# A change to a kernel

A Trainium2 kernel in raw Bass. Each change is traced through the code before it is run; then its result is given, and at the end why.

## The inputs

From the reference program:

~~~python
kernel_name = 'mk_conv_preact_d4_conv_nchw64_r2_d1e8b8'
~~~

The reference program's inputs, by name, type and shape:

~~~text
x: float32 [32, 32, 32, 32]
L0_conv_Wg: float32 [32, 8]
L0_conv_bg: float32 [8]
L0_conv_Wexp: float32 [8, 32, 32, 3, 3]
L0_conv_bexp: float32 [8, 32]
L1_conv_w_route: float32 [4, 32]
L1_conv_b_route: float32 [4]
L1_conv_w_experts: float32 [4, 32, 32, 3, 3]
L2_conv_codebook: float32 [512, 32]
L3_conv_w_grid: float32 [18, 32]
L3_conv_b_grid: float32 [18]
L3_conv_w_conv: float32 [32, 32, 3, 3]
~~~

## The kernel

This version passes the check below. Parts that the changes do not touch are left out, as marked.

~~~python
from contextlib import ExitStack
import numpy as np
import concourse.bass as bass
from concourse import mybir
ALU = mybir.AluOpType
ACT = mybir.ActivationFunctionType
AX = mybir.AxisListType
F32 = mybir.dt.float32
U32 = mybir.dt.uint32
BF16 = mybir.dt.bfloat16
F16 = mybir.dt.float16
B, C, H, W = 32, 32, 32, 32
PIX = H * W
IMG = 4
GROUPS = B // IMG
P = IMG * C
PS = 8
NV = H // PS + 1
PATCHES = NV * NV
WIN = PS + 2
G0 = NV * PS + 2
WROW = WIN * WIN
CUT = PS * WIN
E0 = 8
ROWN = NV * PS * PS
E1 = 4
G1 = W + 2
TAPS = 9
BLK = 4
NBLK = W // BLK
XB = 4
KC = NBLK // XB
XW = BLK + 1
SET = IMG
HALVES = 2
HELD = 4
TURNED = 3
DENSE = 3
STRUNG = HALVES * DENSE
FETCHED = TAPS - STRUNG
TENTS = 3
SPREADS = 4
FETCHES = 3
SHIFT = 14
ZCUTS = 2
CORNERS = 4
TX = W + 2
TY = H + 1
FLATS = 4
EIGHTH = W // 4
CODES = 512
CCH = CODES // 128
TILES = PIX // 128
CHUNKS = TILES
TC = TAPS * C
PARTK = TC // 3
EPS = 1e-5
EXPERT = 3 * C * 3 * C
PICK = EXPERT // 2
ITEMS = PATCHES * IMG
SLICES = 3
XS = IMG * NV * CUT
SLICE = XS + IMG * NV * 3 * C
KEPT = 4
SLICED = 16 * (3 * IMG + 1)
GROUP_TILES = 32
SCORE_HALVES = 20
WHOLE = float(3 << 22)
FAR = 35.0
MIDDLE = FAR * (NBLK - 1) / 2 + (H + 1) / 2
PARTS = 3
INPUTS = ["x", "Wg", "bg", "Wexp", "bexp", "w_route", "b_route", "w_mix", "codebook", "codebook_t",
          "w_grid", "b_grid", "w_conv", "ident", "gate_of", "ones",
          "code_at", "first_rank", "grid", "row_at", "column_at"]
def build(nc, A):
    ctx = ExitStack()
    with ctx:
        def sb(name, shape, dt=F32):
            return ctx.enter_context(nc.sbuf_tensor(name, shape, dt))
        def bank(name):
            return ctx.enter_context(nc.psum_tensor(name, [128, 512], F32))
        def sem(name):
            return ctx.enter_context(nc.semaphore(name))
# ... lines 84 to 90 left out
        bg = sb("bg_sb", [ITEMS, E0])
        wmix = sb("wmix", [3 * C, E1, 3 * C])
        wroute = sb("wroute", [128, IMG, E1])
        broute = sb("broute", [128, E1])
        cb2 = sb("cb2", [128, CODES])
        negone = sb("negone", [C, 1])
# ... lines 97 to 113 left out
        w0 = [a[0:3 * C, XS:].rearrange("p (n i d o) -> p n i d o", i=IMG, d=3, o=C) for a in slices]
        win = arena[:, 0:PATCHES * WROW].rearrange("p (n s) -> p n s", s=WROW)
        pairs = sb("pairs", [128, IMG, EIGHTH, 2, C])
        zrow = arena[0:96, PICK:PICK + ZCUTS * 128].rearrange("p (m n) -> p m n", m=ZCUTS)
        raw = arena[:, 2 * SLICE:].rearrange("p (k i n) -> p k i n", k=KC, i=IMG)
        wsum = sb("wsum", [128, PATCHES])
        feat = sb("feat", [ITEMS, C])
        feat_t = sb("feat_t", [C, ITEMS])
# ... lines 122 to 124 left out
        first_expert = sb("first_expert", [IMG * NV, NV, 2], U32)
        rt_t = sb("rt_t", [2 * E0, PATCHES, IMG])
        gb = sb("gb", [128, 2, PATCHES])
        yc_sb = sb("yc", [128, NV * ROWN])
        yc = yc_sb[:]
        yb = arena[:, SLICE:SLICE + NV * ROWN]
        xp1 = sb("xp1", [128, G1 * G1])
        sm1 = sb("sm1", [128, 4, IMG, E1])
        mix = sb("mix", [3 * C, IMG, 3 * C])
        xn2_sb = sb("xn2", [128, PIX + W])
        xn2 = xn2_sb[:, 0:PIX]
# ... lines 136 to 162 left out
        tent = sb("tent", [128, TENTS, KC, STRUNG, 128])
        xs1 = arena[0:3 * C, 2560:2560 + IMG * H * G1].rearrange("p (i n) -> p i n", i=IMG)
        picked = arena[0:ITEMS, 0:PICK]
        first_picked = [tent[:].rearrange("p u c d n -> p (u c d n)")[0:ITEMS, 0:PICK],
# ... lines 167 to 175 left out
        PO = PT[:, 384:512]
        PP = [P0, P1, P2, P3, P4]
        STRIPS = [P3, P5, P6]
        SCORES = [P0, P1]
        CELLS = [P2, P4]
        w_dram = nc.dram_tensor("picked_weights", [ITEMS, 2, PICK], F32).ap()
        win_dram = nc.dram_tensor("windows", [IMG, C * PATCHES, WROW], F32).ap()
        sum_dram = nc.dram_tensor("window_means", [IMG, C * PATCHES], F32).ap()
        y_dram = nc.dram_tensor("y_patches", [IMG, C * PATCHES, PS * PS], F32).ap()
        z_dram = [nc.dram_tensor(f"z_rows_{h}", [TILES * IMG, STRUNG * 128], F32).ap() for h in range(2)]
        pairs_dram = [nc.dram_tensor(f"row_pairs_{h}", [IMG * TY * TX, 2 * C], F32).ap() for h in range(2)]
# ... lines 187 to 210 left out
        exp_ready = sem("exp_ready")
        route_ready = sem("route_ready")
        route_t = sem("route_t")
        route_t_sb = sem("route_t_sb")
        gate_done = sem("gate_done")
        gate_ready = sem("gate_ready")
        conv0_done = sem("conv0_done")
        conv0_read = sem("conv0_read")
        yc_done = sem("yc_done")
        y_out = [sem(f"y_out{i}") for i in range(IMG)]
        y_in = sem("y_in")
        pooled = sem("pooled")
        xn1_ready = sem("xn1_ready")
        stacked = [sem(f"stacked{n}") for n in range(2)]
        rlog_ready = sem("rlog_ready")
        z_ready = sem("z_ready")
        ez_ready = sem("ez_ready")
        bd_ready = sem("bd_ready")
        conv1_done = sem("conv1_done")
        x2_ready = sem("x2_ready")
        xn2_ready = sem("xn2_ready")
        staged2 = sem("staged2")
        score_done = sem("score_done")
# ... lines 234 to 243 left out
        cells_t = sem("cells_t")
# ... lines 245 to 268 left out
        samp_turned = sem("samp_turned")
        samp_sb = sem("samp_sb")
        conv3_done = sem("conv3_done")
        result_sb = sem("result_sb")
        fin_ready = sem("fin_ready")
        stored = [sem(f"stored{h}") for h in range(2)]
        engines = ctx.enter_context(nc.Block())
        PLACE = {}
        reached = -SHIFT
        for name, many in (("row0", 5), ("row1", 5), ("row2", 5), ("row3", 5), ("y", 5), ("features", 1), ("pool", 4),
                           ("mix", 2), ("conv1", 1), ("norm2", 2), ("scores", SCORE_HALVES), ("spell", 1), ("pick", 1),
                           ("norm3", 2), ("rows", 2), ("near", 3)):
            PLACE[name] = (reached, reached + many)
            reached += many
        def halves_at(g, name, first=0, end=None):
            lo, hi = PLACE[name]
            base = HALVES * GROUP_TILES * (g - 1) + lo
            return range(max(base + first, 0), max(base + (hi - lo if end is None else end), 0))
        ALL = GROUPS * GROUP_TILES
        LEFT = HALVES * (ALL - GROUP_TILES) - SHIFT
        ON_POOL = {"features": (0,), "pool": (0,), "mix": (0,), "conv1": (0,), "norm2": (0,)}
        for name in ("scores", "spell", "pick", "norm3", "rows", "near"):
            ON_POOL[name] = (0, 1)
        def added_by_pool(J):
            if J >= LEFT:
                return False
            reached = (J + SHIFT) % (HALVES * GROUP_TILES) - SHIFT
            name = [name for name, (lo, hi) in PLACE.items() if lo <= reached < hi][0]
            return J % HALVES in ON_POOL.get(name, ())
        POOL_SUMS = [0]
        for J in range(HALVES * ALL):
            POOL_SUMS.append(POOL_SUMS[-1] + added_by_pool(J))
        def by_pool(J):
            return POOL_SUMS[J + 1]
        def by_dve(J):
            return J + 1 - POOL_SUMS[J + 1]
        def beside_score(t, i):
            n = IMG * t + i
            return SCORE_HALVES * n // (IMG * TILES), SCORE_HALVES * (n + 1) // (IMG * TILES)
        MOST = (NV - 1) * NV
        def root_at(g, n):
            if n == 0:
                return max(4 * g - 3, 0)
            return 4 * g + n + (1 if g < GROUPS - 1 else 0)
        @engines.sync
        def _(sp):
# ... lines 315 to 326 left out
            def store(b, h):
                sp.wait_ge(fin_ready, 2 * b + h + 1)
                sp.dma_start(A["out"][P * b:P * (b + 1), 512 * h:512 * (h + 1)],
                             fin[:, 512 * h:512 * (h + 1)]).then_inc(stored[h], 16)
            def spread_rows(N):
                if N >= ALL:
                    return
                b, n = divmod(N, GROUP_TILES)
                if n == 0:
                    sp.wait_ge(rows_out, 16 * (b + 1))
                if N >= SPREADS:
                    sp.wait_ge(tent_ready, N - SPREADS + 1)
                src = z_dram[b % 2]
                sp.dma_start(zs[:, N % SPREADS, :],
                             bass.AP(src.tensor, src.offset + STRUNG * 128 * n, [[0, 128], [1, STRUNG * 128]])
                             ).then_inc(spread_in[N % SPREADS], 16)
            def load_picture(b):
# ... lines 344 to 349 left out
                for q in range(XB):
                    for k in range(KC):
                        x = BLK * (XB * k + q) + 1
                        sp.dma_start(raw[H * q:H * (q + 1), k],
                                     bass.AP(src.tensor, src.offset + 2 * C * (IMG * TX + x),
                                             [[IMG * TX * 2 * C, H], [TX * 2 * C, IMG], [1, XW * 2 * C]])
                                     ).then_inc(picture_loaded[q], 16)
            def pair_top(b):
                dst = pairs_dram[b % 2]
                for i in range(IMG):
                    sp.dma_start(bass.AP(dst.tensor, dst.offset + 2 * C * (TX * i + 1) + C,
                                         [[EIGHTH * 2 * C, 4], [2 * C, EIGHTH], [1, C]]),
                                 pairs[0:4, i, :, 0]).then_inc(top_out[b % 2], 16)
            def half(J):
                N, d = divmod(J, HALVES)
                if d > 0:
                    return
                b, n = divmod(N, GROUP_TILES)
                spread_rows(N + SPREADS + 1)
                if n == 5 and b > 0:
                    store(b - 1, 1)
                if n == 21:
                    store(b, 0)
            def features_out(k):
                sp.wait_ge(wsum_ready, k + 1)
                sp.dma_start(sum_dram.rearrange("i (c n) -> (i c) n", c=C), wsum[:]).then_inc(wsum_out, 16)
            def features_in(k):
                sp.wait_ge(wsum_out, 16 * (k + 1))
                sp.dma_start(feat[:], sum_dram.rearrange("i (n c) -> n i c", c=C)).then_inc(feat_loaded, 16)
            def windows(k):
                sp.wait_ge(win_ready, k + 1)
                if k > 0:
                    sp.wait_ge(sliced[0], SLICED * 2 * k)
                    sp.wait_ge(sliced[1], SLICED * 2 * k)
                    sp.wait_ge(sliced[2], SLICED * k)
                for i in range(IMG):
                    sp.dma_start(win_dram[i].rearrange("(c n) s -> c (n s)", c=C),
                                 win[C * i:C * (i + 1)].rearrange("p n s -> p (n s)")).then_inc(win_out[i], 16)
            def store_weights(k, h):
                sp.wait_ge(w_picked[h], 16 * k)
                sp.dma_start(w_dram[:, h, :], picked).then_inc(w_out, 16)
            def stack_rows(g):
                sp.wait_ge(xn1_ready, g + 1)
                for i in range(IMG):
                    for dy in range(3):
                        sp.dma_start(xs1[C * dy:C * (dy + 1), i], xp1[C * i:C * (i + 1), G1 * dy:G1 * (dy + H)]
                                     ).then_inc(stacked[i // 2], 16)
            def load_slice(k, v):
                if v >= SLICES:
                    sp.wait_ge(conv0_done, NV * k + v - SLICES + 1)
                elif v == 0:
                    for i in range(IMG):
                        sp.wait_ge(win_out[i], 16 * (k + 1))
                    if k > 0:
                        sp.wait_ge(w_out, 16 * 2 * k)
                        sp.wait_ge(conv0_done, NV * k - 1)
                elif v == 2 and k > 0:
                    sp.wait_ge(rows_out, 16 * k)
                s = v % SLICES
                for i in range(IMG):
                    a = win_dram[i].rearrange("(p c) s -> c p s", c=C)[:, NV * v:NV * (v + 1)]
                    for dy in range(3):
                        sp.dma_start(xs0[s][C * dy:C * (dy + 1), i], a[:, :, dy * WIN:dy * WIN + CUT]
                                     ).then_inc(sliced[s], 16)
                if k > 0:
                    sp.dma_start(w0[s].rearrange("p n i d o -> p (n i) (d o)"),
                                 w_dram[IMG * NV * v:IMG * NV * (v + 1)].rearrange("n h (p w) -> (h p) n w", w=3 * C)
                                 ).then_inc(sliced[s], 16)
            def front(g):
                k = g + 1 if g + 1 < GROUPS else None
                def at(name, first=0, end=None):
                    for J in halves_at(g, name, first, end):
                        half(J)
                full = MOST * C // PATCHES
                def y_out_rows(part, rows, n0, n1):
                    sp.wait_ge(yc_done, NV * g + rows)
                    if part == 0 and g > 0:
                        sp.wait_ge(y_in, 16 * 2 * IMG * g)
                    for i in range(IMG):
                        sp.dma_start(y_dram[i].rearrange("(p c) s -> c p s", c=C)[:, n0:n1],
                                     yc[C * i:C * (i + 1), PS * PS * n0:PS * PS * n1].rearrange(
                                         "c (p s) -> c p s", s=PS * PS)).then_inc(y_out[i], 16)
                def y_in_rows(part, c0, c1):
                    for i in range(IMG):
                        sp.wait_ge(y_out[i], 16 * (2 * g + part + 1))
                        sp.dma_start(yb[C * i + c0:C * i + c1, :],
                                     y_dram[i].rearrange("(c n) s -> c (n s)", c=C)[c0:c1]).then_inc(y_in, 16)
                at("row0", 0, 3)
                if g > 0:
                    load_slice(g, 2)
                at("row0", 3)
                load_slice(g, SLICES)
                for v in range(1, NV - 1):
                    at(f"row{v}")
                    if v + SLICES < NV:
                        load_slice(g, v + SLICES)
                    if v == 2 and k:
                        features_out(k)
                y_out_rows(0, NV - 1, 0, MOST)
                if k:
                    features_in(k)
                y_in_rows(0, 0, full)
                y_out_rows(1, NV, MOST, PATCHES)
                at("y", 0, 2)
                y_in_rows(1, full, C)
                at("y", 2)
                if k:
                    windows(k)
                at("features")
                stack_rows(g)
                at("pool")
                at("mix")
                at("conv1")
                at("norm2")
                for t in range(TILES):
# ... lines 465 to 497 left out
        def _(pool):
            pool.wait_ge(zeroed, 1)
            for i in range(IMG):
                r = slice(C * i, C * (i + 1))
                pool.dma_start(wroute[r, i, :], A["w_route"]).then_inc(loaded_later, 16)
            pool.dma_start(wmix[:], A["w_mix"]).then_inc(loaded_later, 16)
            pool.dma_start(broute[:], A["b_route"].partition_broadcast(128)).then_inc(loaded_later, 16)
            pool.dma_start(cb2[0:C, :], A["codebook_t"]).then_inc(loaded_later, 16)
# ... lines 506 to 510 left out
            def pick_weights(k, h):
# ... lines 512 to 521 left out
                pool.indirect_dma_start(picked, None, A["Wexp"],
                                        bass.IndirectOffsetOnAxis(ap=expert[:, h:h + 1], axis=0)).then_inc(w_picked[h], 16)
            def pick_first(v):
                n = slice(IMG * NV * v, IMG * NV * (v + 1))
                if v == 0:
                    pool.wait_ge(expert_ready, 1)
                else:
                    pool.wait_ge(first_named, 16 * (NV - 1))
                for h in range(2):
                    at = expert[0:IMG * NV, h:h + 1] if v == 0 else first_expert[:, v, h:h + 1]
                    pool.indirect_dma_start(first_picked[h][n], None, A["Wexp"],
                                            bass.IndirectOffsetOnAxis(ap=at, axis=0)).then_inc(first_in[v], 16)
            grid0 = xp0[:].rearrange("p (h w) -> p h w", w=G0)
            def clear_edges(h):
                dst = pairs_dram[h]
                for x in (0, TX - 1):
                    pool.dma_start(bass.AP(dst.tensor, dst.offset + 2 * C * x,
                                           [[IMG * TX * 2 * C, TY], [TX * 2 * C, IMG], [1, 2 * C]]),
                                   fetched[0:TY, 0].rearrange("p k q c -> p (k q c)")[:, 0:IMG * 2 * C].rearrange(
                                       "p (i n) -> p i n", i=IMG)).then_inc(edges_out[h], 16)
                for y, a in ((0, 0), (TY - 1, 1)):
                    pool.dma_start(bass.AP(dst.tensor, dst.offset + 2 * C * (IMG * TX * y + 1) + C * a,
                                           [[2 * C, W], [TX * 2 * C, IMG], [1, C]]),
                                   fetched[0:W, 0].rearrange("p k q c -> p (k q c)")[:, 0:IMG * C].rearrange(
                                       "p (i n) -> p i n", i=IMG)).then_inc(edges_out[h], 16)
# ... lines 547 to 565 left out
            def windows(k):
                pool.wait_ge(xn0_ready, k + 1)
                if k > 0:
                    pool.wait_ge(conv0_done, NV * k)
                if k > 1:
                    for h in range(2):
                        pool.wait_ge(w_picked[h], 16 * (k - 1))
                for v in range(NV):
                    a = grid0[:, PS * v:PS * v + WIN, :]
                    m = pool.tensor_copy(win[:, NV * v:NV * (v + 1), :].rearrange("p n (r q) -> p n r q", q=WIN),
                                         bass.AP(a.tensor, a.offset, [a.ap[0], [PS, NV], [G0, WIN], [1, WIN]]))
                m.then_inc(win_ready, 1)
            def subtract(g):
                pool.wait_ge(columns_ready, g + 1)
                if g > 1:
                    pool.wait_ge(strip_read, HALVES * GROUP_TILES * (g - 1))
                shape = [128, IMG * TILES, STRUNG, XW]
                e = near[:, g % 2].rearrange("p i t d x -> p (i t) d x")
                v = pos[:, 0].rearrange("p i (t k) -> p (i t) k", k=TAPS)[:, :, 0:STRUNG].unsqueeze(3)
                pool.tensor_tensor(e, v.broadcast_to(shape),
                                   column_at[:].unsqueeze(1).unsqueeze(1).broadcast_to(shape), ALU.subtract
                                   ).then_inc(away_ready, 1)
            def add_columns(J):
                N, d = divmod(J, HALVES)
                y = strip[:, J % HELD]
                pool.wait_ge(strip_read, J + 1)
                pool.tensor_tensor(y[:, :, 0:2], y[:, :, 0:2], y[:, :, 2:4], ALU.add).then_inc(summing, 1)
                pool.wait_ge(summing, 2 * by_pool(J) - 1)
                pool.tensor_tensor(y[:, :, 0], y[:, :, 0], y[:, :, 4], ALU.add).then_inc(summing, 1)
                if N >= TURNED:
                    pool.wait_ge(samp_turned, N - TURNED + 1)
                pool.wait_ge(summing, 2 * by_pool(J))
                pool.tensor_tensor(samp[:, N % TURNED, PARTK * d:PARTK * (d + 1)], y[:, :, 0], y[:, :, 1], ALU.add
                                   ).then_inc(summed, 1)
            def half(J):
                N, d = divmod(J, HALVES)
                if d == 1:
                    fetch(N + FETCHES, 0)
                if J > 0 and added_by_pool(J - 1):
                    add_columns(J - 1)
                if d == 1:
                    fetch(N + FETCHES, 1)
                    fetch(N + FETCHES, 2)
# ... lines 609 to 615 left out
                def at(name, first=0, end=None):
                    for J in halves_at(g, name, first, end):
                        half(J)
# ... lines 619 to 643 left out
        def _(act):
            def load_x(k):
                if k >= KEPT:
                    act.wait_ge(fin_ready, 2 * (k - KEPT + 1))
                act.dma_start(kept[:, k % KEPT, :], A["x"][P * k:P * (k + 1), :]).then_inc(x_loaded[k % KEPT], 16)
            def root(g, n):
                act.wait_ge(var_ready, root_at(g, n) + 1)
                act.activation(sd[:], ve[:], ACT.Sqrt).then_inc(sd_ready, 1)
            def copy_result(k):
                t = k % TILES
                if t % 4 == 0 and k >= TILES:
                    act.wait_ge(stored[t // 4], 16 * (k // TILES))
                act.wait_ge(conv3_done, k + 1)
                act.copy(fin[:, 128 * t:128 * (t + 1)], PO).then_inc(result_sb, 1)
            def copy_samples(N):
                act.wait_ge(samp_turned, N + 1)
                act.copy(samp_t[:, N % SET], PT[0:PARTK, 0:384].rearrange("p (r n) -> p r n", r=3)).then_inc(samp_sb, 1)
# ... lines 661 to 674 left out
            def order_picture(b, i):
                if b >= GROUPS:
                    return
                if i == 0:
                    for q in range(XB):
                        act.wait_ge(picture_loaded[q], 16 * KC * (b + 1))
                if b > 1:
                    act.wait_ge(strip_done, HALVES * (GROUP_TILES * (b - 1) - IMG + i + 1))
                act.copy(picture[:, b % 2, i].rearrange("p k (c x) -> p k c x", c=C),
                         raw[:, :, i].rearrange("p k (x y c) -> p k y c x", x=XW, y=2)[:, :, 0]).then_inc(picture_ready, 1)
# ... lines 685 to 697 left out
            def store_first(v):
                n = slice(IMG * NV * v, IMG * NV * (v + 1))
                act.wait_ge(first_in[v], 16 * 2)
                for h in range(2):
                    act.dma_start(w_dram[n, h, :], first_picked[h][n]).then_inc(first_out[v], 16)
            def load_first(v):
                s = v % SLICES
                if v == 1:
                    for i in range(IMG):
                        act.wait_ge(win_out[i], 16)
                if v >= SLICES:
                    act.wait_ge(conv0_done, v - SLICES + 1)
                act.wait_ge(first_out[v], 16 * 2)
                act.dma_start(w0[s].rearrange("p n i d o -> p (n i) (d o)"),
                              w_dram[IMG * NV * v:IMG * NV * (v + 1)].rearrange("n h (p w) -> (h p) n w", w=3 * C)
                              ).then_inc(sliced[s], 16)
            def route(k):
                act.wait_ge(diff_ready, k + 1)
                act.activation(lg[:, 2], lg[:, 1], ACT.Exp).then_inc(exp_ready, 1)
            def front(g):
                k = g + 1 if g + 1 < GROUPS else None
                def at(name, first=0, end=None):
                    for J in halves_at(g, name, first, end):
                        half(J)
                if k and k >= KEPT:
                    load_x(k)
                at("row0", 0, 3)
                if k:
                    root(k, 0)
                at("row0", 3)
                for v in range(1, NV - 1):
                    at(f"row{v}")
                at("y")
                at("features")
                root(g, 1)
                at("pool", 0, 3)
                act.wait_ge(z_ready, g + 1)
                act.activation(sm1[:, 2], sm1[:, 1], ACT.Exp, scale=-1.0).then_inc(ez_ready, 1)
                at("pool", 3)
                at("mix")
                if k:
                    route(k)
                at("conv1")
                root(g, 2)
                act.wait_ge(xn2_ready, g + 1)
                def stage(t, i):
                    n = IMG * (TILES * g + t) + i
                    if n >= IMG:
                        act.wait_ge(score_done, n - IMG + 1)
                    act.copy(xs2[2 * C * (i % 2):2 * C * (i % 2) + C, i // 2, :], xn2[C * i:C * (i + 1), 128 * t:128 * (t + 1)]).then_inc(staged2, 1)
                def spell(t):
                    act.wait_ge(code_ready, TILES * g + t + 1)
                    if TILES * g + t > 0:
                        act.wait_ge(spelt_done, TILES * g + t)
                    for i in range(IMG):
                        m = act.activation(diag[:, i, :], ident_h[:], ACT.Copy, scale=code_f[:, t % 2, i:i + 1])
                    m.then_inc(diag_ready, 1)
                def copy_spelt(t):
                    act.wait_ge(spelt_done, TILES * g + t + 1)
                    if TILES * g + t > 0:
                        act.wait_ge(onehot_ready, TILES * g + t)
                    act.copy(spelt[:], P2[:, :]).then_inc(spelt_sb, 1)
                for i in range(IMG):
                    stage(0, i)
                at("norm2")
                for t in range(TILES):
                    for i in range(IMG):
                        if t < TILES - 1:
                            stage(t + 1, i)
                        at("scores", *beside_score(t, i))
                        if i == 0 and t > 0:
                            spell(t - 1)
                        if i == 1 and t > 0:
                            copy_spelt(t - 1)
# ... lines 772 to 791 left out
                for r in range(4):
                    act.dma_start(bass.AP(dst.tensor, dst.offset + 2 * C * (IMG * TX + EIGHTH * r + 1),
                                          [[IMG * TX * 2 * C, H], [TX * 2 * C, IMG], [1, EIGHTH * 2 * C]]),
                                  pairs[r:128:4].rearrange("p i n y c -> p i (n y c)")).then_inc(pairs_out[g % 2], 16)
# ... lines 796 to 835 left out
        def _(dve):
            def x_of(g):
                return kept[:, g % KEPT, :]
            def stat(src, h):
                dve.bn_stats(stats[:, h, :], src[:, h * 512:(h + 1) * 512])
            def norm(g, n, src, dst):
                for h in range(2):
                    if n == 0 or (n > 1 and h > 0):
                        stat(src, h)
                dve.drain()
                dve.bn_aggr(mv[:], stats[:])
                dve.drain()
                dve.tensor_scalar(ve[:], mv[:, 1:2], EPS, None, ALU.add).then_inc(var_ready, 1)
                dve.wait_ge(sd_ready, root_at(g, n) + 1)
                dve.reciprocal(nr[:, 0:1], sd[:])
                dve.drain()
                dve.tensor_tensor(nr[:, 1:2], ve[:], nr[:, 0:1], ALU.mult)
                dve.drain()
                dve.tensor_scalar(nr[:, 2:3], nr[:, 1:2], sd[:], 0.5, ALU.add, ALU.mult)
                dve.drain()
                dve.reciprocal(nr[:, 3:4], nr[:, 2:3])
                dve.drain()
                return dve.tensor_scalar(dst, src if len(dst.shape) == 2 else src.rearrange("p (h w) -> p h w", w=W),
                                         mv[:, 0:1], nr[:, 3:4], ALU.subtract, ALU.mult)
# ... lines 860 to 948 left out
            def add_x(b, h):
                dve.wait_ge(result_sb, TILES * b + 4 * (h + 1))
                c = slice(512 * h, 512 * (h + 1))
                dve.tensor_tensor(fin[:, c], fin[:, c], x_of(b)[:, c], ALU.add).then_inc(fin_ready, 1)
            grid0 = xp0[:].rearrange("p (h w) -> p h w", w=G0)
            def normalise(k):
                dve.wait_ge(x_loaded[k % KEPT], 16 * (k // KEPT + 1))
                if k > 0:
                    dve.wait_ge(win_ready, k)
                norm(k, 0, x_of(k), grid0[:, 1:H + 1, 1:W + 1]).then_inc(xn0_ready, 1)
            def features(k):
                dve.drain()
                a = xp0[:]
                dve.tensor_reduce(rowsum, bass.AP(a.tensor, a.offset, [a.ap[0], [G0, G0], [PS, NV], [1, WIN]]),
                                  AX.X, ALU.add)
                dve.drain()
                a = rowsum
                dve.tensor_reduce(wsum[:].rearrange("p (v h) -> p v h", h=NV),
                                  bass.AP(a.tensor, a.offset, [a.ap[0], [PS * NV, NV], [1, NV], [NV, WIN]]),
                                  AX.X, ALU.add)
                dve.drain()
                dve.tensor_scalar(wsum[:], wsum[:], 1.0 / (WIN * WIN), None, ALU.mult).then_inc(wsum_ready, 1)
            def copy_features(k):
                dve.wait_ge(feat_turned, k + 1)
                dve.tensor_copy(feat_t[:], P4[0:C, 128:128 + ITEMS]).then_inc(feat_sb, 1)
            def route(k):
                dve.wait_ge(logit_ready, k + 1)
                dve.tensor_tensor(lg[:, 0], P4[0:ITEMS, 0:E0], bg[:], ALU.add)
                dve.drain()
                dve.tensor_reduce(mx[:, 0:1], lg[:, 0], AX.X, ALU.max)
                dve.drain()
                dve.tensor_scalar(lg[:, 1], lg[:, 0], mx[:, 0:1], None, ALU.subtract).then_inc(diff_ready, 1)
                dve.scalar_tensor_tensor(out=lg[:, 3], in0=lg[:, 0], scalar=mx[:, 0:1], in1=rank[:],
                                         op0=ALU.is_equal, op1=ALU.mult)
                dve.drain()
                dve.tensor_reduce(mx[:, 1:2], lg[:, 3], AX.X, ALU.max)
                dve.drain()
                if k == 1:
                    for v in range(NV):
                        dve.wait_ge(first_in[v], 16 * 2)
                elif k > 1:
                    for h in range(2):
                        dve.wait_ge(w_picked[h], 16 * (k - 1))
                for h in range(2):
                    m = dve.tensor_scalar(expert[:, h:h + 1], mx[:, 1:2], -2.0, float(2 * E0 + h), ALU.mult, ALU.add)
                m.then_inc(expert_ready, 1)
                dve.tensor_scalar(lg[:, 4], lg[:, 3], mx[:, 1:2], None, ALU.is_equal)
            def gates(k):
                dve.wait_ge(exp_ready, k + 1)
                dve.tensor_reduce(mx[:, 2:3], lg[:, 2], AX.X, ALU.add)
                dve.drain()
                dve.reciprocal(mx[:, 3:4], mx[:, 2:3])
                dve.drain()
                dve.tensor_scalar(lg[:, 5], lg[:, 4], mx[:, 3:4], None, ALU.mult).then_inc(route_ready, 1)
            def copy_route(k):
                dve.wait_ge(route_t, k + 1)
                dve.tensor_copy(rt_t[:].rearrange("p n i -> p (n i)"), P4[0:2 * E0, 256:256 + ITEMS]).then_inc(route_t_sb, 1)
            def copy_gates(k):
                dve.wait_ge(gate_done, k + 1)
                dve.tensor_copy(gb[:].rearrange("p a n -> p (a n)"), P4[:, 384:384 + 2 * PATCHES]).then_inc(gate_ready, 1)
            def front(g):
                k = g + 1 if g + 1 < GROUPS else None
                xres = x_of(g)
                def at(name, first=0, end=None):
                    for J in halves_at(g, name, first, end):
                        half(J)
                def gate(v):
                    dve.wait_ge(conv0_done, NV * g + v + 1)
                    y = yc[:, v * ROWN:(v + 1) * ROWN].rearrange("p (n s) -> p n s", s=PS * PS)
                    n = slice(NV * v, NV * (v + 1))
                    shape = [128, NV, PS * PS]
                    dve.tensor_tensor(y, PP[v % 2][:, 0:ROWN].rearrange("p (n s) -> p n s", s=PS * PS),
                                      gb[:, 1, n].unsqueeze(2).broadcast_to(shape), ALU.add).then_inc(conv0_read, 1)
                    dve.drain()
                    dve.scalar_tensor_tensor(out=y, in0=y, scalar=0.0, in1=gb[:, 0, n].unsqueeze(2).broadcast_to(shape),
                                             op0=ALU.max, op1=ALU.mult).then_inc(yc_done, 1)
                dve.drain()
                for v in range(NV - 1):
# ... lines 1027 to 1030 left out
                    if v == 1 and k:
                        features(k)
                    at(f"row{v}", 3)
                gate(NV - 1)
                at("y")
                if k:
                    copy_features(k)
                at("features")
                dve.wait_ge(y_in, 16 * 2 * IMG * (g + 1))
                for v in range(H // PS):
                    x = xres[:, PS * W * v:PS * W * (v + 1)].rearrange("p (r h q) -> p r h q", r=PS, q=PS)
                    y = yb[:, ROWN * v:ROWN * v + PS * PS * (W // PS)].rearrange("p (h r q) -> p r h q", r=PS, q=PS)
                    dve.tensor_tensor(x, x, y, ALU.add)
                dve.drain()
                grid1 = xp1[:].rearrange("p (h w) -> p h w", w=G1)[:, 1:H + 1, 1:W + 1]
                if g > 0:
                    dve.wait_ge(conv1_done, 2 * g)
# ... lines 1048 to 1059 left out
                dve.wait_ge(rlog_ready, g + 1)
                dve.tensor_tensor(sm1[:, 1], P0[:, 0:IMG * E1].rearrange("p (i e) -> p i e", e=E1),
                                  broute[:].unsqueeze(1).broadcast_to([128, IMG, E1]), ALU.add).then_inc(z_ready, 1)
                at("pool", 3, 4)
                dve.wait_ge(ez_ready, g + 1)
# ... lines 1065 to 1067 left out
                dve.drain()
                for e in range(E1):
                    for i in range(IMG):
                        share = sm1[0:3 * C, 0, i, e:e + 1]
# ... lines 1072 to 1079 left out
                m.then_inc(bd_ready, 1)
                at("mix")
                if k:
                    route(k)
                def second_residual(h):
                    dve.wait_ge(conv1_done, 2 * g + h + 1)
                    x = xres[:, 512 * h:512 * (h + 1)]
                    dve.tensor_tensor(x, x, PP[1 + h][:, :], ALU.add).then_inc(x2_ready, 1)
                second_residual(0)
                if k:
                    gates(k)
                at("conv1")
                dve.drain()
                stat(xres, 0)
                second_residual(1)
                dve.drain()
                if g > 0:
                    dve.wait_ge(cells_t, FLATS * g)
                norm(g, 2, xres, xn2).then_inc(xn2_ready, 1)
                at("norm2")
                def unit(t, i):
                    n = IMG * (TILES * g + t) + i
                    dve.wait_ge(score_done, n + 1)
                    dve.max(top[:, i, :], SCORES[n % 2][:, :])
                    dve.drain()
                    dve.max_index(code[:, i, :], top[:, i, :], SCORES[n % 2][:, :]).then_inc(score_read, 1)
                def compare(t):
                    dve.wait_ge(spelt_sb, TILES * g + t + 1)
                    if TILES * g + t > 0:
                        dve.wait_ge(q_done, TILES * g + t)
                    for c in range(CCH):
                        m = dve.tensor_scalar(onehot[:, c, :], spelt[:], code_at[:, c:c + 1], None, ALU.is_equal)
                    m.then_inc(onehot_ready, 1)
                def residual(h):
                    c = slice(512 * h, 512 * (h + 1))
                    dve.wait_ge(q_done, TILES * g + 4 * (h + 1))
                    dve.tensor_tensor(q2[:, c], P4[:, :], xn2[:, c], ALU.subtract).then_inc(q_read, 1)
                    dve.drain()
                    dve.tensor_tensor(q2[:, c], q2[:, c], xn2[:, c], ALU.add)
                    dve.drain()
                    dve.tensor_tensor(xres[:, c], xres[:, c], q2[:, c], ALU.add)
                    dve.drain()
# ... lines 1122 to 1182 left out
            normalise(0)
            features(0)
            dve.wait_ge(loaded, LOADS)
            copy_features(0)
            route(0)
            gates(0)
            copy_route(0)
            copy_gates(0)
# ... lines 1191 to 1197 left out
        def _(pe):
            def convolve(k):
                pe.wait_ge(samp_sb, SET * (k + 1))
                for r in range(3):
                    for i in range(IMG):
                        m = pe.matmul(PO[C * i:C * (i + 1), :], wc[:, r, :], samp_t[:, i, r, :],
                                      start=(r == 0), stop=(r == 2))
                m.then_inc(conv3_done, 1)
# ... lines 1206 to 1235 left out
            def half(J):
                N, d = divmod(J, HALVES)
                strips(N, d)
                if d == 1 and N % SET == 1 and N > SET:
                    convolve(N // SET - 1)
                if d == 0 and N > 1:
                    turn_samples(N - 2)
            def features(k):
                pe.wait_ge(feat_loaded, 16 * (k + 1))
                if k == 0:
                    pe.wait_ge(loaded, LOADS)
                else:
                    pe.wait_ge(cells_sb, FLATS * (k - 1))
                pe.transpose(P4[0:C, 128:128 + ITEMS], feat[:], ident[0:ITEMS, 0:ITEMS]).then_inc(feat_turned, 1)
            def weigh_features(k):
                pe.wait_ge(feat_sb, k + 1)
                pe.matmul(P4[0:ITEMS, 0:E0], feat_t[:], wg[:], start=True, stop=True).then_inc(logit_ready, 1)
            def turn_route(k):
                pe.wait_ge(route_ready, k + 1)
                pe.transpose(P4[0:2 * E0, 256:256 + ITEMS], lg[:, 4:6].rearrange("p a e -> p (a e)"),
                             ident[0:ITEMS, 0:ITEMS]).then_inc(route_t, 1)
            def spread_gates(k):
                pe.wait_ge(route_t_sb, k + 1)
                for a in range(2):
                    for i in range(IMG):
                        m = pe.matmul(P4[C * i:C * (i + 1), 384 + PATCHES * a:384 + PATCHES * (a + 1)], spread[:, a, :],
                                      rt_t[:, :, i], start=True, stop=True)
                m.then_inc(gate_done, 1)
            def front(g):
                k = g + 1 if g + 1 < GROUPS else None
                def at(name, first=0, end=None):
                    for J in halves_at(g, name, first, end):
                        half(J)
                def conv(v):
# ... lines 1270 to 1275 left out
                    for n in range(NV):
                        for dx in range(3):
                            for i in range(IMG):
                                a = xs0[s][:, i, n, dx:CUT]
                                a = bass.AP(a.tensor, a.offset, [a.ap[0], [WIN, PS], [1, PS]])
                                m = pe.matmul(PP[v % 2][C * i:C * (i + 1), PS * PS * n:PS * PS * (n + 1)],
                                              w0[s][:, n, i, dx, :], a, start=(dx == 0), stop=(dx == 2))
                    m.then_inc(conv0_done, 1)
                for v in range(NV - 1):
                    conv(v)
                    at(f"row{v}")
                conv(NV - 1)
                at("y")
                if k:
                    features(k)
                at("features")
                if k:
                    weigh_features(k)
                at("pool")
                pe.wait_ge(pooled, g + 1)
                pe.matmul(P0[:, 0:IMG * E1], ones[:], sm1[:, 3].rearrange("p i e -> p (i e)"), start=True, stop=True).then_inc(rlog_ready, 1)
                at("mix")
                pe.wait_ge(bd_ready, g + 1)
                for n in range(2):
                    pe.wait_ge(stacked[n], 16 * 6 * (g + 1))
                if g > 0:
                    pe.wait_ge(cells_sb, FLATS * g)
                grid1 = xs1.rearrange("p i (h w) -> p i h w", w=G1)
                for h in range(2):
                    for dx in range(3):
                        for i in range(IMG):
                            m = pe.matmul(PP[1 + h][C * i:C * (i + 1), :], mix[:, i, C * dx:C * (dx + 1)],
                                          grid1[:, i, H // 2 * h:H // 2 * (h + 1), dx:dx + W],
                                          start=(dx == 0), stop=(dx == 2))
                    m.then_inc(conv1_done, 1)
                    if h == 0:
                        at("conv1")
                at("norm2")
                pe.wait_ge(x2_ready, 2 * (g + 1))
                def scores(t, i):
                    n = IMG * (TILES * g + t) + i
                    pe.wait_ge(staged2, n + 1)
                    if n >= 2:
                        pe.wait_ge(score_read, n - 1)
                    half = slice(2 * C * (i % 2), 2 * C * (i % 2 + 1))
                    pe.matmul(SCORES[n % 2][:, :], xs2[half, i // 2, :], cb2[half, :], start=True, stop=True
                              ).then_inc(score_done, 1)
                def spell(t):
                    pe.wait_ge(diag_ready, TILES * g + t + 1)
                    if TILES * g + t > 0:
                        pe.wait_ge(spelt_sb, TILES * g + t)
                    pe.matmul(P2[:, :], ones_h[:], diag[:].rearrange("p i n -> p (i n)"), start=True, stop=True
                              ).then_inc(spelt_done, 1)
                def pick_code(t):
# ... lines 1330 to 1334 left out
                    for c in range(CCH):
                        for part in range(PARTS):
                            for i in range(IMG):
                                m = pe.matmul(P4[C * i:C * (i + 1), 128 * (t % 4):128 * (t % 4 + 1)],
                                              codes_b[:, part, C * c:C * (c + 1)], onehot[:, c, 128 * i:128 * (i + 1)],
                                              start=(c == 0 and part == 0), stop=(c == CCH - 1 and part == PARTS - 1))
                    m.then_inc(q_done, 1)
                for t in range(TILES):
# ... lines 1343 to 1382 left out
                at("near")
            features(0)
            weigh_features(0)
            turn_route(0)
# ... lines 1387 to 1396 left out
LOADS = 16 * (11 + IMG)
LOADS_LATER = 16 * (IMG + 5 + 3)
def constants():
# ... lines 1400 to 1411 left out
    return {
        "ident": np.eye(128, dtype=f),
        "gate_of": gate,
        "ones": np.ones((128, 128), f),
        "code_at": np.arange(CODES, dtype=f).reshape(CCH, 128).T,
        "first_rank": np.tile(np.arange(E0, 0, -1, dtype=f), (ITEMS, 1)),
        "grid": grid.reshape(128, 2, TILES * TAPS),
        "row_at": np.stack([MIDDLE - (np.arange(128, dtype=f) % H + 1) - FAR * (XB * c + np.arange(128) // H)
                            for c in range(KC)], 1).astype(f),
        "column_at": np.arange(1, XW + 1, dtype=f),
    }
def kernel(**inputs):
    import concourse.bacc as bacc
    from concourse.bass_utils import run_bass_kernel_spmd
    a = {k: np.asarray(v) for k, v in inputs.items()}
    arrays = {
        "x": a["x"].reshape(B * C, PIX),
        "Wg": a["L0_conv_Wg"],
        "bg": a["L0_conv_bg"],
        "Wexp": a["L0_conv_Wexp"].transpose(0, 3, 2, 4, 1).reshape(2 * E0, PICK),
        "bexp": a["L0_conv_bexp"],
        "w_route": a["L1_conv_w_route"].T,
        "b_route": a["L1_conv_b_route"],
        "w_mix": a["L1_conv_w_experts"].transpose(3, 2, 0, 4, 1).reshape(3 * C, E1, 3 * C),
        "codebook": a["L2_conv_codebook"],
        "codebook_t": a["L2_conv_codebook"].T,
        "w_grid": a["L3_conv_w_grid"].T,
        "b_grid": a["L3_conv_b_grid"],
        "w_conv": a["L3_conv_w_conv"].transpose(2, 3, 1, 0).reshape(TC, C),
    }
    arrays.update(constants())
    arrays = {f"in_{k}": np.ascontiguousarray(v) for k, v in arrays.items()}
    nc = bacc.Bacc("TRN2", target_bir_lowering=False, num_devices=1)
    aps = {k: nc.dram_tensor(f"in_{k}", arrays[f"in_{k}"].shape, mybir.dt.from_np(arrays[f"in_{k}"].dtype),
                             kind="ExternalInput").ap() for k in INPUTS}
    aps["out"] = nc.dram_tensor("out", (B * C, PIX), F32, kind="ExternalOutput").ap()
    build(nc, aps)
    r = run_bass_kernel_spmd(nc, [arrays], core_ids=[0])
    return r.results[0]["out"].reshape(B, C, H, W)
~~~

## The check

Each version is built for the chip and then run in the instruction-level simulator with its race detector on. The run must end, and the outputs must be finite and agree with the reference within bounds. A version can fail by a data race, a semaphore race, a deadlock, NaN or inf, wrong values, a read of memory that it has not written, or a refusal by the build. The simulator fills memory that was never written with NaN and refuses most reads of bytes that still belong to an earlier tile.

## Change 1, to the kernel above

~~~diff
--- before.py
+++ after.py
@@ -64,7 +64,7 @@
 KEPT = 4
 SLICED = 16 * (3 * IMG + 1)
 GROUP_TILES = 32
-SCORE_HALVES = 20
+SCORE_HALVES = 25
 WHOLE = float(3 << 22)
 FAR = 35.0
 MIDDLE = FAR * (NBLK - 1) / 2 + (H + 1) / 2
@@ -221,7 +221,7 @@
         y_in = sem("y_in")
         pooled = sem("pooled")
         xn1_ready = sem("xn1_ready")
-        stacked = [sem(f"stacked{n}") for n in range(2)]
+        stacked = sem("stacked")
         rlog_ready = sem("rlog_ready")
         z_ready = sem("z_ready")
         ez_ready = sem("ez_ready")
@@ -275,7 +275,7 @@
         engines = ctx.enter_context(nc.Block())
         PLACE = {}
         reached = -SHIFT
-        for name, many in (("row0", 5), ("row1", 5), ("row2", 5), ("row3", 5), ("y", 5), ("features", 1), ("pool", 4),
+        for name, many in (("row0", 4), ("row1", 4), ("row2", 4), ("row3", 4), ("y", 4), ("features", 1), ("pool", 4),
                            ("mix", 2), ("conv1", 1), ("norm2", 2), ("scores", SCORE_HALVES), ("spell", 1), ("pick", 1),
                            ("norm3", 2), ("rows", 2), ("near", 3)):
             PLACE[name] = (reached, reached + many)
@@ -391,9 +391,9 @@
             def stack_rows(g):
                 sp.wait_ge(xn1_ready, g + 1)
                 for i in range(IMG):
-                    for dy in range(3):
-                        sp.dma_start(xs1[C * dy:C * (dy + 1), i], xp1[C * i:C * (i + 1), G1 * dy:G1 * (dy + H)]
-                                     ).then_inc(stacked[i // 2], 16)
+                    a = xp1[C * i:C * (i + 1), :]
+                    sp.dma_start(xs1[:, i], bass.AP(a.tensor, a.offset, [a.ap[0], [G1, 3], [1, G1 * H]])
+                                 ).then_inc(stacked, 16)
             def load_slice(k, v):
                 if v >= SLICES:
                     sp.wait_ge(conv0_done, NV * k + v - SLICES + 1)
@@ -448,8 +448,8 @@
                 y_out_rows(0, NV - 1, 0, MOST)
                 if k:
                     features_in(k)
+                y_out_rows(1, NV, MOST, PATCHES)
                 y_in_rows(0, 0, full)
-                y_out_rows(1, NV, MOST, PATCHES)
                 at("y", 0, 2)
                 y_in_rows(1, full, C)
                 at("y", 2)
@@ -729,15 +729,15 @@
                     at(f"row{v}")
                 at("y")
                 at("features")
+                at("pool", 0, 1)
                 root(g, 1)
-                at("pool", 0, 3)
+                at("pool", 1, 3)
                 act.wait_ge(z_ready, g + 1)
                 act.activation(sm1[:, 2], sm1[:, 1], ACT.Exp, scale=-1.0).then_inc(ez_ready, 1)
                 at("pool", 3)
                 at("mix")
                 if k:
                     route(k)
-                at("conv1")
                 root(g, 2)
                 act.wait_ge(xn2_ready, g + 1)
                 def stage(t, i):
@@ -759,6 +759,7 @@
                     act.copy(spelt[:], P2[:, :]).then_inc(spelt_sb, 1)
                 for i in range(IMG):
                     stage(0, i)
+                at("conv1")
                 at("norm2")
                 for t in range(TILES):
                     for i in range(IMG):
@@ -1086,16 +1087,16 @@
                     x = xres[:, 512 * h:512 * (h + 1)]
                     dve.tensor_tensor(x, x, PP[1 + h][:, :], ALU.add).then_inc(x2_ready, 1)
                 second_residual(0)
+                dve.drain()
+                stat(xres, 0)
+                second_residual(1)
+                dve.drain()
+                if g > 0:
+                    dve.wait_ge(cells_t, FLATS * g)
+                norm(g, 2, xres, xn2).then_inc(xn2_ready, 1)
                 if k:
                     gates(k)
                 at("conv1")
-                dve.drain()
-                stat(xres, 0)
-                second_residual(1)
-                dve.drain()
-                if g > 0:
-                    dve.wait_ge(cells_t, FLATS * g)
-                norm(g, 2, xres, xn2).then_inc(xn2_ready, 1)
                 at("norm2")
                 def unit(t, i):
                     n = IMG * (TILES * g + t) + i
@@ -1291,13 +1292,13 @@
                 at("features")
                 if k:
                     weigh_features(k)
-                at("pool")
+                at("pool", 0, 2)
                 pe.wait_ge(pooled, g + 1)
                 pe.matmul(P0[:, 0:IMG * E1], ones[:], sm1[:, 3].rearrange("p i e -> p (i e)"), start=True, stop=True).then_inc(rlog_ready, 1)
+                at("pool", 2)
                 at("mix")
                 pe.wait_ge(bd_ready, g + 1)
-                for n in range(2):
-                    pe.wait_ge(stacked[n], 16 * 6 * (g + 1))
+                pe.wait_ge(stacked, 16 * IMG * (g + 1))
                 if g > 0:
                     pe.wait_ge(cells_sb, FLATS * g)
                 grid1 = xs1.rearrange("p i (h w) -> p i h w", w=G1)
@@ -1308,8 +1309,7 @@
                                           grid1[:, i, H // 2 * h:H // 2 * (h + 1), dx:dx + W],
                                           start=(dx == 0), stop=(dx == 2))
                     m.then_inc(conv1_done, 1)
-                    if h == 0:
-                        at("conv1")
+                at("conv1")
                 at("norm2")
                 pe.wait_ge(x2_ready, 2 * (g + 1))
                 def scores(t, i):
@@ -1432,7 +1432,7 @@
         "bexp": a["L0_conv_bexp"],
         "w_route": a["L1_conv_w_route"].T,
         "b_route": a["L1_conv_b_route"],
-        "w_mix": a["L1_conv_w_experts"].transpose(3, 2, 0, 4, 1).reshape(3 * C, E1, 3 * C),
+        "w_mix": a["L1_conv_w_experts"].transpose(2, 3, 0, 4, 1).reshape(3 * C, E1, 3 * C),
         "codebook": a["L2_conv_codebook"],
         "codebook_t": a["L2_conv_codebook"].T,
         "w_grid": a["L3_conv_w_grid"].T,
~~~

### Trace

1. The hunks, in the diff's order.
 - `SCORE_HALVES` goes 20 to 25, and five `PLACE` entries go 5 to 4. This touches the numbering of the halves and the pool/DVE split.
 - `stacked` becomes one semaphore in place of two.
 - `stack_rows`: four DMAs in place of twelve, from `xp1` to `xs1`, with a hand-built source pattern.
 - SP `front`: `y_out_rows(1, ...)` moves ahead of `y_in_rows(0, ...)`. This touches `y_out[i]`, `y_dram`, `yb`.
 - ACT: one pool half moves before `root(g, 1)`; `at("conv1")` moves after the first `stage` calls.
 - DVE: the second residual and `norm(g, 2, ...)` move before `gates(k)` and `at("conv1")`.
 - PE: the pool halves split 2 and 2 around the `ones` matmul; a new `stacked` wait; `at("conv1")` moves after both `h` passes (P1, P2).
 - Host: the `w_mix` transpose swaps its first two axes.

2. Numbering of the halves. The old total is 25+1+4+2+1+2+20+1+1+2+2+3 = 64; the new one is 20+1+4+2+1+2+25+1+1+2+2+3 = 64, which equals HALVES * GROUP_TILES. New places: row0 -14 to -11, row3 -2 to 1, y 2 to 5, features 6, pool 7 to 10, mix 11 and 12, conv1 13, norm2 14 and 15, scores 16 to 40, then spell at 41 as before. `at("row0", 3)` now covers one half, and `at("y", 2)` two. `beside_score` over 32 units ends at 25*32/32 = 25, so no half is dropped. `POOL_SUMS` is recomputed from the same table, and features at 6 now falls to the pool by parity, so `by_pool` and `by_dve` follow it. The counts close.

3. Row stacking. The source pattern is `[a.ap[0], [G1, 3], [1, G1 * H]]`: 32 channels, three shifts of 34, runs of 34*32 = 1088. The last element is 2*34+1087 = 1155, and a row of `xp1` holds 34*34 = 1156, so it stays inside. The later steps run along the partition, as the Trainium skill's DMA page requires of an SBUF-side pattern; a repeated source element is allowed there. The destination `xs1[:, i]` is 96 rows of 1088, the same 104448 elements. In flat order, row 3*c + dy receives channel c, shift dy. The shapes differ, [32, 3, 1088] against [96, 1088]; whether the builder minds, the Trainium skill does not say.

4. Do the weights match the new row order? The weight axes are E, out, in, dy, dx. The old transpose (3, 2, 0, 4, 1) gives row dy*32 + c; the new one (2, 3, 0, 4, 1) gives in first, hence row 3*c + dy. `reshape(3 * C, E1, 3 * C)` keeps that. `share = sm1[0:3 * C, 0, i, e:e + 1]` derives from a matmul with `ones`, which gives every partition the same sum, so row order does not matter to it. The contraction pairs the same rows, so values agree.

5. The new `stacked` count. Each group adds four DMAs of 16, or 64, and PE waits 16 * IMG * (g + 1): 64 for g = 0, 256 for g = 3, 512 for g = 7. Can increments of group g+1 reach the wait of group g? `stack_rows(g + 1)` waits for `xn1_ready`, and DVE writes that `xp1` only after `dve.wait_ge(conv1_done, 2 * g)` with g the later group, so PE has passed its earlier wait. Each wait needs the full total. It closes.

6. The swap on SP. `y_out_rows(0, NV - 1, 0, MOST)` issues, per image, one DMA with `.then_inc(y_out[i], 16)`. `y_out_rows(1, NV, MOST, PATCHES)` issues a second, on the same `y_out[i]`. `y_in_rows(part, ...)` waits `sp.wait_ge(y_out[i], 16 * (2 * g + part + 1))`.
 In the old order, part 0's wait for 16*(2g+1) came before part 1 was issued, so only the first DMA could meet it. In the new order, for g = 0, i = 0: DMA A (patches 0 to 19) is issued after `yc_done` 4, then DMA B (patches 20 to 24) after `yc_done` 5, and only then comes `wait_ge(y_out[0], 16)`. A and B can add 32 in total, and the wait asks for 16.

7. Does anything order A's completion before B's increments? Between them SP has `sp.wait_ge(yc_done, NV * g + rows)`, a wait on DVE's gate, not on A. For k present, `features_in(k)` also lies between: its `wsum_out` wait concerns another DMA, and its own load is not waited for here. The `y_in` guard is taken only for part 0 and concerns the previous group. Nothing waits on `y_out[i]` before B. The Trainium skill's DMA page says that two DMAs in flight sharing one semaphore can fill the count with early completions of the later one, and that completion is not FIFO per issuing engine. For g = 3 the threshold is 16*7 = 112, with A bringing 96 to 112 and B 112 to 128; for g = 7 it is 240, the same case. So the wait of 16*(2g+1) can be met by a mix of A's and B's increments.

8. What would follow in data? `full` = 20*32//25 = 25, so part 0 reads flat rows 0 to 624 of `y_dram[i]`, all written by A (rows 0 to 639). If B fills the count, the load reads rows of A that have not landed. Part 1 waits 16*(2g+2), a full total, which is sound, but it comes after the faulty load has been issued. The data hazard is a consequence of the semaphore one.

9. DVE and ACT reorder. DVE now runs `second_residual(0)`, drain, `stat`, `second_residual(1)`, drain, `norm`, then `gates`. `second_residual(1)` waits `conv1_done` 2g+2; PE now issues both passes without halves between. ACT runs `route(k)` on `diff_ready`, issued earlier by DVE, then `root(g, 2)`, whose `var_ready` DVE gives inside `norm`. `gates` waits `exp_ready`, already issued by ACT. `norm` uses `mv`, `ve`, `nr`, `stats`, `sd`; `gates` uses `lg` and `mx`, so no buffer is shared. No cycle shows here.

10. Pool halves. ACT runs half 7 before `root(g, 1)`, and PE runs 7 and 8 before `pooled`. The bodies of ACT's and DVE's `half`, and part of DVE's `front`, are left out, so their full cross-waits cannot be closed. PE's `strips` uses P3, P5, P6, apart from P0, P1, P2 of the moved matmuls. The swap's other wait, `yc_done` 5(g+1), is met by `gate(NV - 1)`, which DVE issues before `at("y")`, after PE's `conv(NV - 1)`, so it closes no cycle.

11. Weighing. The shape difference of step 3 and the unseen halves of step 10 are open but unsupported by a printed line. The fault of steps 6 and 7 is present in every group from g = 0, before the row stacking is reached: two unordered DMAs feed one semaphore under an intermediate wait. The forecast is a semaphore race on `y_out[i]`, with a stale read of `y_dram` behind it.

Verdict before the run: it fails with a semaphore race (chance of passing: 4 in 100).

### Result

The version failed with a semaphore race.

~~~text
SemaphoreRace: SP (I-158) waits for semaphore $150 y_out0 >= 16, which can be met by SP (I-146) (incremented it to 16) and also by SP (I-153) (incremented it to 32): on hardware the wait may pass after either.
~~~

## Trying a fix

Steps 6 and 7 found this. I-158 is the image 0, group 0 wait of `y_in_rows(0, ...)`; I-146 (reaching 16) is the part 0 store, I-153 (reaching 32) the part 1 store. The early issue can stay if part 1 counts on `y_tail`, one semaphore for four images.

~~~diff
--- before.py
+++ after.py
@@ -219,4 +219,5 @@
         yc_done = sem("yc_done")
         y_out = [sem(f"y_out{i}") for i in range(IMG)]
+        y_tail = sem("y_tail")
         y_in = sem("y_in")
         pooled = sem("pooled")
@@ -429,8 +430,8 @@
                         sp.dma_start(y_dram[i].rearrange("(p c) s -> c p s", c=C)[:, n0:n1],
                                      yc[C * i:C * (i + 1), PS * PS * n0:PS * PS * n1].rearrange(
-                                         "c (p s) -> c p s", s=PS * PS)).then_inc(y_out[i], 16)
+                                         "c (p s) -> c p s", s=PS * PS)).then_inc(y_out[i] if part == 0 else y_tail, 16)
                 def y_in_rows(part, c0, c1):
                     for i in range(IMG):
-                        sp.wait_ge(y_out[i], 16 * (2 * g + part + 1))
+                        sp.wait_ge(y_out[i] if part == 0 else y_tail, 16 * (1 if part == 0 else IMG) * (g + 1))
                         sp.dma_start(yb[C * i + c0:C * i + c1, :],
                                      y_dram[i].rearrange("(c n) s -> c (n s)", c=C)[c0:c1]).then_inc(y_in, 16)
~~~

Part 0 needs 16 * (g + 1) on `y_out[i]`, part 1 needs 64 * (g + 1) on `y_tail`: both full totals, and SP issues the next group's increments after these waits. Part 1 also reads rows 625 to 639 from part 0, already awaited. The added semaphore replaces the one saved at `stacked`. A left-out use of `y_out`, or a deadlock among the unseen halves, could still fail, but neither seems likely. Chance of passing: 87 in 100.

The patched version passed the check.

The pass confirms that the early part 1 store runs under this check once it counts on `y_tail`, and that no other fault of change 1 shows; the patched version was not run on a chip. It cures the fault and keeps the new order. It gives up the per-image wait of part 1: each of those loads now waits for the tail stores of all four images. No other printed place shows the slip.

## Why change 1 failed

A wait for at least a count is safe from an increment it did not count if that increment is ordered after the wait, or after the increments it did count. Before the change the part 0 wait gave the first of these orders: SP issued part 1 only after it. The change gave neither order: SP issued part 1 before that wait, without first waiting for the part 0 stores. On a chip the load into `yb` could then read rows of `y_dram` not yet written (not run).

The trace in hindsight. The forecast was right, and steps 6 and 7 decided it: an intermediate threshold on one semaphore, with two stores issued and nothing between them that waits for the first. The patched version differs only in how the two store passes are counted, so its pass settles, for the check, the shape doubt of step 3 and the reordered halves of steps 9 and 10. Step 10 could not settle them by reading, since the bodies of ACT's and DVE's `half` are left out.

To carry over. When a DMA is moved ahead of a wait on a semaphore it also increments, check that the wait's threshold is the full total of everything issued on it by then, or that the moved DMA is ordered after the increments that the wait counts; otherwise give it such an order, or count it on a semaphore of its own.
